# A change to a kernel

A Trainium2 kernel in Tile. Each change is traced through the code before it is run; then its result is given, and at the end why.

## The inputs

From the reference program:

~~~python
kernel_name = 'mk_xattn_seq_d1_seqx_r4_95ed9b'
~~~

The reference program's inputs, by name, type and shape:

~~~text
x: float32 [4, 512, 512]
ctx_2048: float32 [4, 512, 512]
mask_BxS2_bf1: bool [4, 512]
L0_xattn_ln1_w: float32 [512]
L0_xattn_ln1_b: float32 [512]
L0_xattn_q_w: float32 [512, 512]
L0_xattn_q_b: float32 [512]
L0_xattn_k_w: float32 [512, 512]
L0_xattn_k_b: float32 [512]
L0_xattn_v_w: float32 [512, 512]
L0_xattn_v_b: float32 [512]
L0_xattn_cproj_w: float32 [512, 512]
L0_xattn_cproj_b: float32 [512]
L0_xattn_ln2_w: float32 [512]
L0_xattn_ln2_b: float32 [512]
L0_xattn_fc_w: float32 [512, 2048]
L0_xattn_fc_b: float32 [2048]
L0_xattn_proj_w: float32 [2048, 512]
L0_xattn_proj_b: float32 [512]
~~~

## The kernel

This version passes the check below.

~~~python
from contextlib import ExitStack
import numpy as np
import concourse.bass as bass
import concourse.tile as tile
from concourse import mybir
from concourse.bass import ts
from concourse.masks import make_identity
from concourse._compat import with_exitstack
F32 = mybir.dt.float32
U8 = mybir.dt.uint8
AF = mybir.ActivationFunctionType
ALU = mybir.AluOpType
PSUM = bass.MemoryType.PSUM
FMAX = float(np.finfo(np.float32).max)
EPS = 1e-5
P = 128
B, L, D, H = 4, 512, 512, 16
HD = D // H
INNER = 4 * D
NT = L // P
ND = D // P
NG = ND
HG = H // NG
NF = INNER // P
NQ = 4
FQ = NF // NQ
NI = P // HD
NW = B * NG
AHEAD = 3
LAG = 4
WARM = 16
LN1W, LN1B, QB, KB, LN2W, LN2B, FCB = 0, 4, 8, 12, 16, 20, 24
NVEC = 24 + NF
@with_exitstack
def xattn_block(ctx: ExitStack, tc: tile.TileContext, x, encT, mask, q_w, k_w, v_w, c_w, fc_w, p_w, vecs, rows, out):
    nc = tc.nc
    scale = float(np.float32(1.0) / np.sqrt(HD).astype(np.float32))
    const = ctx.enter_context(tc.tile_pool(name="const", bufs=1))
    one = ctx.enter_context(tc.tile_pool(name="one", bufs=1))
    two = ctx.enter_context(tc.tile_pool(name="two", bufs=2))
    kqp = ctx.enter_context(tc.tile_pool(name="kqp", bufs=4))
    five = ctx.enter_context(tc.tile_pool(name="five", bufs=5))
    six = ctx.enter_context(tc.tile_pool(name="six", bufs=6))
    tiles = ctx.enter_context(tc.tile_pool(name="tiles", bufs=4))
    small = ctx.enter_context(tc.tile_pool(name="small", bufs=4))
    ps_sc = ctx.enter_context(tc.tile_pool(name="ps_sc", bufs=1, space=PSUM))
    ps_acc = ctx.enter_context(tc.tile_pool(name="ps_acc", bufs=4, space=PSUM))
    ctx.enter_context(tc.manual_schedule())
    ident = const.tile([P, P], F32, tag="ident", name="ident")
    vec = const.tile([P, NVEC], F32, tag="vec", name="vec")
    row = const.tile([P, 3, D], F32, tag="row", name="row")
    m8 = const.tile([P, B, L], U8, tag="m8", name="m8")
    nhalf = const.tile([P, NT], F32, tag="nhalf", name="nhalf")
    wc = const.tile([P, ND, D], F32, tag="wc", name="wc")
    S = {}
    def acc_tile(name):
        return ps_acc.tile([P, D], F32, tag="acc", name=name)
    def ln_stat(key, t, src):
        if t == 0:
            S["mv", key] = small.tile([P, NT, 2], F32, tag="mv", name=f"mv{key[0]}_{key[1]}")
        st = small.tile([P, 6], F32, tag="st", name=f"st{key[0]}_{key[1]}_{t}")
        nc.vector.bn_stats(st, src)
        nc.vector.bn_aggr(S["mv", key][:, t, :], st)
    def ln_rs(key):
        ve = small.tile([P, NT], F32, tag="ve", name=f"ve{key[0]}_{key[1]}")
        nc.gpsimd.tensor_scalar(ve, S["mv", key][:, :, 1], EPS, 1.0, ALU.add, ALU.mult)
        rs = small.tile([P, NT], F32, tag="rs", name=f"rs{key[0]}_{key[1]}")
        nc.gpsimd.tensor_tensor(rs, ve, nhalf, ALU.pow)
        S["rs", key] = rs
    def ln_norm(key, t, dst, src):
        nc.vector.tensor_scalar(
            dst, src, S["mv", key][:, t, 0:1], S["rs", key][:, t : t + 1], ALU.subtract, ALU.mult
        )
    def ln_turn(key, d, xn, dst):
        w, bi = (LN1W, LN1B) if key[0] == 1 else (LN2W, LN2B)
        tp = acc_tile(f"tp{key[0]}_{key[1]}_{d}")
        for t in range(NT):
            nc.tensor.transpose(tp[:, ts(t, P)], xn[t][:, ts(d, P)], ident)
        wd, bd = vec[:, w + d : w + d + 1], vec[:, bi + d : bi + d + 1]
        if d % 2:
            nc.vector.tensor_scalar(dst[:, d, :], tp, wd, bd, ALU.mult, ALU.add)
        else:
            nc.scalar.activation(dst[:, d, :], tp, AF.Identity, bias=bd, scale=wd)
    def queue(b):
        return nc.gpsimd if b else nc.sync
    def load_enc(b):
        S["eT", b] = one.tile([P, ND, L], F32, tag="encT", name=f"encT_{b}")
        for d in range(ND):
            queue(b).dma_start(out=S["eT", b][:, d, :], in_=encT[b, ts(d, P), :])
    def load_x(b):
        S["xn", b] = [tiles.tile([P, D], F32, tag="xn", name=f"xn1_{b}_{t}") for t in range(NT)]
        for t in range(NT):
            queue(b).dma_start(out=S["xn", b][t], in_=x[b, ts(t, P), :])
    def ln1(b):
        xn = S["xn", b]
        for t in range(NT):
            ln_stat((1, b), t, xn[t])
        ln_rs((1, b))
        for t in range(NT):
            ln_norm((1, b), t, xn[t], xn[t])
    def ln1_turn(b, d):
        if d == 0:
            S["xT", b] = one.tile([P, ND, L], F32, tag="xT", name=f"xT_{b}")
        ln_turn((1, b), d, S["xn", b], S["xT", b])
    def make_mb(b):
        mb = one.tile([P, L], F32, tag="mb", name=f"mb_{b}")
        nc.vector.tensor_scalar(mb, m8[:, b, :], 0.0, FMAX, ALU.is_equal, ALU.mult)
        S["mb", b] = mb
    def load_w(w):
        g = w % NG
        for n, src in (("wk", k_w), ("wq", q_w), ("wv", v_w)):
            S[n, w] = two.tile([P, ND, P], F32, tag=n, name=f"{n}_{w}")
            nc.gpsimd.dma_start(out=S[n, w], in_=src[:, g, :, :])
    def prep_k(w):
        b, g = divmod(w, NG)
        kT = kqp.tile([P, L], F32, tag="kT", name=f"kT_{w}")
        acc = acc_tile(f"acck_{w}")
        for d in range(ND):
            nc.tensor.matmul(acc, S["wk", w][:, d, :], S["eT", b][:, d, :], start=(d == 0), stop=(d == ND - 1))
        nc.scalar.activation(kT, acc, AF.Identity, bias=vec[:, KB + g : KB + g + 1], scale=1.0)
        S["kT", w] = kT
    def prep_q(w):
        b, g = divmod(w, NG)
        qT = kqp.tile([P, L], F32, tag="qT", name=f"qT_{w}")
        acc = acc_tile(f"accq_{w}")
        for d in range(ND):
            nc.tensor.matmul(acc, S["wq", w][:, d, :], S["xT", b][:, d, :], start=(d == 0), stop=(d == ND - 1))
        nc.vector.tensor_scalar(qT, acc, vec[:, QB + g : QB + g + 1], -scale, ALU.add, ALU.mult)
        S["qT", w] = qT
    def prep_v(w):
        b, g = divmod(w, NG)
        v = five.tile([P, NT, P], F32, tag="v", name=f"v_{w}")
        acc = acc_tile(f"accv_{w}")
        for t in range(NT):
            for d in range(ND):
                nc.tensor.matmul(
                    acc[:, ts(t, P)], S["eT", b][:, d, ts(t, P)], S["wv", w][:, d, :],
                    start=(d == 0), stop=(d == ND - 1),
                )
        bias = row[:, 0, ts(g, P)]
        nc.vector.tensor_tensor(
            v, acc.rearrange("p (t f) -> p t f", t=NT), bias[:, None, :].broadcast_to([P, NT, P]), ALU.add
        )
        S["v", w] = v
    def scores(w, qt):
        if qt == 0:
            S["sums", w] = small.tile([P, NT, HG], F32, tag="sums", name=f"sums_{w}")
        qT, kT, sums = S["qT", w], S["kT", w], S["sums", w]
        sc = ps_sc.tile([P, HG, L], F32, tag="sc", name=f"sc_{w}_{qt}")
        for h in range(HG):
            r = slice(h * HD, (h + 1) * HD)
            nc.tensor.matmul(sc[:, h, :], qT[r, ts(qt, P)], kT[r, :], start=True, stop=True)
        ps = []
        for h in range(HG):
            s = six.tile([P, L], F32, tag="s", name=f"s_{w}_{qt}_{h}")
            mn = small.tile([P, 1], F32, tag="mn", name=f"mn_{w}_{qt}_{h}")
            nc.vector.tensor_tensor_reduce(
                out=s, in0=sc[:, h, :], in1=S["mb", w // NG], scale=1.0, scalar=FMAX,
                op0=ALU.add, op1=ALU.min, accum_out=mn,
            )
            nc.scalar.activation(s, s, AF.Exp, bias=mn, scale=-1.0, accum_out=sums[:, qt, h : h + 1])
            ps.append(s)
        S["ps", w, qt] = ps
    def turn(w, qt):
        half, q = divmod(qt, 2)
        if q == 0:
            S["tb", w, half] = two.tile([P, NI, 2, NT, HG, HD], F32, tag="tb", name=f"tb_{w}_{half}")
        tb = S["tb", w, half]
        for h in range(HG):
            nc.vector.transpose(tb[:, :, q, :, h, :].rearrange("p j t q -> p t j q"), S["ps", w, qt][h])
        if q == 0:
            return
        pT = one.tile([P, NI, 2, NT, HG, HD], F32, tag="pT", name=f"pT_{w}_{half}")
        for d in range(NI):
            for i in (0, 2, 1, 3):
                j = (i + d) % NI
                nc.sync.dma_start(out=pT[ts(j, HD), i], in_=tb[ts(i, HD), j])
        S["pT", w, half] = pT
    def over_sums(w, half):
        rs = small.tile([P, 2 * HG], F32, tag="rsum", name=f"rsum_{w}_{half}")
        nc.vector.reciprocal(rs, S["sums", w][:, 2 * half : 2 * half + 2, :].rearrange("p t h -> p (t h)"))
        rr = two.tile([P, 2 * HG, HD], F32, tag="rr", name=f"rr_{w}_{half}")
        nc.vector.tensor_copy(rr, rs[:, :, None].broadcast_to([P, 2 * HG, HD]))
        S["rr", w, half] = rr.rearrange("p a d -> p (a d)")
    def turn_sums(w, half):
        tp = acc_tile(f"tpr_{w}_{half}")
        for q in range(2):
            nc.tensor.transpose(tp[:, ts(q, P)], S["rr", w, half][:, ts(q, P)], ident)
        rb = two.tile([P, 2 * P], F32, tag="rb", name=f"rb_{w}_{half}")
        nc.scalar.copy(rb, tp[:, : 2 * P])
        S["rb", w, half] = rb
    def attend(w, half):
        b, g = divmod(w, NG)
        if g == 0 and half == 0:
            S["oT", b] = one.tile([P, NG, L], F32, tag="oT", name=f"oT_{b}")
        v, pT = S["v", w], S["pT", w, half]
        av = acc_tile(f"av_{w}_{half}")
        for t in range(NT):
            for h in range(HG):
                nc.tensor.matmul(
                    av[ts(h, HD), : 2 * P].rearrange("p (a i q) -> p a i q", a=2, i=NI),
                    v[:, t, ts(h, HD)],
                    pT[:, :, :, t, h, :].rearrange("p i a q -> p a i q"),
                    start=(t == 0), stop=(t == NT - 1),
                )
        nc.vector.tensor_tensor(
            S["oT", b][:, g, ts(half, 2 * P)], av[:, : 2 * P], S["rb", w, half], ALU.mult
        )
    def load_hid(b, ts_):
        for t in ts_:
            S["hid", b, t] = six.tile([P, D], F32, tag="hid", name=f"hid_{b}_{t}")
            nc.gpsimd.dma_start(out=S["hid", b, t], in_=x[b, ts(t, P), :])
        for t in ts_:
            nc.gpsimd.tensor_tensor(S["hid", b, t], S["hid", b, t], row[:, 1, :], ALU.add)
    def cproj(b, t):
        acc = acc_tile(f"accc_{b}_{t}")
        for g in range(NG):
            nc.tensor.matmul(acc, S["oT", b][:, g, ts(t, P)], wc[:, g, :], start=(g == 0), stop=(g == NG - 1))
        h = S["hid", b, t]
        nc.vector.tensor_tensor(h, acc, h, ALU.add)
        ln_stat((2, b), t, h)
    def ln2(b):
        ln_rs((2, b))
        S["yn", b] = [tiles.tile([P, D], F32, tag="xn", name=f"xn2_{b}_{t}") for t in range(NT)]
        for t in range(NT):
            h = S["hid", b, t]
            ln_norm((2, b), t, S["yn", b][t], h)
            nc.gpsimd.tensor_tensor(h, h, row[:, 2, :], ALU.add)
    def ln2_turn(b, d):
        if d == 0:
            S["yT", b] = one.tile([P, ND, L], F32, tag="yT", name=f"yT_{b}")
        ln_turn((2, b), d, S["yn", b], S["yT", b])
    def load_fc(b, f):
        S["fw", b, f] = tiles.tile([P, ND, P], F32, tag="fw", name=f"fw_{b}_{f}")
        nc.gpsimd.dma_start(out=S["fw", b, f], in_=fc_w[:, f, :, :])
    def load_p(b, f):
        S["pw", b, f] = tiles.tile([P, D], F32, tag="pw", name=f"pw_{b}_{f}")
        nc.gpsimd.dma_start(out=S["pw", b, f], in_=p_w[ts(f, P), :])
    def fc(b, f):
        q, k = divmod(f, FQ)
        if f == 0:
            for e in range(FQ - 1):
                load_fc(b, e)
        if f + FQ - 1 < NF:
            load_fc(b, f + FQ - 1)
        if k == 0:
            S["gT", b, q] = two.tile([P, FQ, L], F32, tag="gT", name=f"gT_{b}_{q}")
        acc = acc_tile(f"accf_{b}_{f}")
        for d in range(ND):
            nc.tensor.matmul(acc, S["fw", b, f][:, d, :], S["yT", b][:, d, :], start=(d == 0), stop=(d == ND - 1))
        nc.scalar.activation(
            S["gT", b, q][:, k, :], acc, AF.Gelu_apprx_tanh, bias=vec[:, FCB + f : FCB + f + 1], scale=1.0
        )
        if q == 0:
            load_p(b, f)
    def proj(b, q, t):
        acc = acc_tile(f"accp_{b}_{q}_{t}")
        for k in range(FQ):
            nc.tensor.matmul(
                acc, S["gT", b, q][:, k, ts(t, P)], S["pw", b, q * FQ + k], start=(k == 0), stop=(k == FQ - 1)
            )
        h = S["hid", b, t]
        nc.vector.tensor_tensor(h, acc, h, ALU.add)
        if q == NQ - 1:
            nc.sync.dma_start(out=out[b, ts(t, P), :], in_=h)
        elif t == NT - 1:
            for k in range(FQ):
                load_p(b, (q + 1) * FQ + k)
    CHAIN, TURN = 3.4, 0.5
    def do(fn):
        return [(0.0, fn)]
    def A(w):
        if w >= NW:
            return []
        return do(lambda: load_w(w + 1) if w + 1 < NW else None) + [
            (CHAIN, lambda: prep_k(w)),
            (CHAIN, lambda: prep_q(w)),
            (CHAIN, lambda: prep_v(w)),
        ]
    def C(b):
        return [(CHAIN, lambda t=t: cproj(b, t)) for t in range(NT)]
    def turns1(b):
        return [(TURN, lambda d=d: ln1_turn(b, d)) for d in range(ND)]
    def turns2(b):
        return [(TURN, lambda d=d: ln2_turn(b, d)) for d in range(ND)]
    def FC(b, q):
        return [(CHAIN, lambda f=f: fc(b, f)) for f in range(q * FQ, (q + 1) * FQ)]
    def PJ(b, q):
        return [(CHAIN, lambda t=t: proj(b, q, t)) for t in range(NT)]
    def inputs(b):
        return do(lambda: load_x(b)), do(lambda: load_enc(b)) + do(lambda: ln1(b))
    def run(work, budget=None):
        spent = 0.0
        while work and (budget is None or spent + work[0][0] / 2 <= budget):
            cost, fn = work.pop(0)
            fn()
            spent += cost
        return spent
    load_x(0)
    nc.scalar.dma_start(out=vec, in_=vecs)
    make_identity(nc, ident)
    nc.gpsimd.memset(nhalf, -0.5)
    load_enc(0)
    load_w(0)
    warm = acc_tile("warm")
    for _ in range(WARM):
        nc.tensor.matmul(warm[:, :P], ident, ident, start=True, stop=True)
    nc.sync.dma_start(out=m8, in_=mask[None, :, :].broadcast_to([P, B, L]))
    nc.sync.dma_start(out=row, in_=rows[None, :, :].broadcast_to([P, 3, D]))
    ln1(0)
    make_mb(0)
    load_w(1)
    prep_k(0)
    run(turns1(0))
    prep_q(0)
    first = [[] for _ in range(NW)]
    later = [[] for _ in range(NW)]
    first[0] = [(CHAIN, lambda: prep_v(0))] + A(1) + A(2)
    x1, x2 = inputs(1)
    first[1] = x1 + A(3) + x2 + turns1(1)
    later[1] = A(4)
    first[2] = A(5)
    first[3] = A(6)
    for b in range(1, B):
        w = b * NG
        p = b - 1
        lo, hi = (do(lambda p=p, r=r: load_hid(p, r)) for r in ((0, 1), (2, 3)))
        a3 = A(w + AHEAD)
        p3 = PJ(b - 2, 3) if b > 1 else []
        x1, x2 = inputs(b + 1) if b + 1 < B else ([], [])
        x3 = turns1(b + 1) if b + 1 < B else []
        first[w] = x1 + lo + a3[:-1] + p3 + hi + a3[-1:] + x2 + x3
        later[w] = C(p)
        a3 = A(w + 1 + AHEAD)
        first[w + 1] = do(lambda p=p: ln2(p)) + a3 + turns2(p) + FC(p, 0) + FC(p, 1)
        first[w + 2] = A(w + 2 + AHEAD) + PJ(p, 0) + FC(p, 2)
        f3 = FC(p, 3)
        first[w + 3] = A(w + 3 + AHEAD) + PJ(p, 1) + f3[:2]
        if b + 1 < B:
            first[w + 3] += PJ(p, 2) + f3[2:]
    nc.gpsimd.dma_start(out=wc, in_=c_w)
    for w in range(NW):
        if w and w % NG == 0:
            make_mb(w // NG)
        work, rest = first[w], later[w]
        share = sum(c for c, _ in work + rest) / NT
        due = 0.0
        for qt in range(NT):
            u = w * NT + qt
            ready = u >= LAG and u % 2 == 0
            at = divmod((u - LAG) // 2, 2)
            if ready:
                turn_sums(*at)
            scores(w, qt)
            if ready:
                attend(*at)
            if qt == 2:
                work, rest = work + rest, []
            due += share / 2
            due -= run(work, due)
            turn(w, qt)
            if u % 2 == 1:
                over_sums(w, qt // 2)
            due += share / 2
            due -= run(work, due)
        run(work + rest)
    b = B - 1
    p2, p3 = PJ(b - 1, 2), PJ(b - 1, 3)
    run(p2[:1])
    turn_sums(NW - 1, 0)
    attend(NW - 1, 0)
    run(p2[1:] + f3[2:])
    turn_sums(NW - 1, 1)
    attend(NW - 1, 1)
    load_hid(b, (0, 1))
    run(p3[:2])
    load_hid(b, (2, 3))
    run(C(b))
    ln2(b)
    run(p3[2:])
    run(turns2(b))
    f3 = FC(b, 3)
    run(FC(b, 0) + FC(b, 1) + PJ(b, 0) + FC(b, 2) + PJ(b, 1) + f3[:2] + PJ(b, 2) + f3[2:] + PJ(b, 3))
def kernel(**inputs):
    import concourse.bacc as bacc
    from concourse.bass_utils import run_bass_kernel_spmd
    a = {k.replace("L0_xattn_", ""): np.ascontiguousarray(v) for k, v in inputs.items()}
    def chunks(v):
        return v.reshape(-1, P).T
    def by_partition(w):
        return np.ascontiguousarray(w.reshape(-1, P, w.shape[1]).transpose(1, 0, 2))
    def by_chunk(w):
        return np.ascontiguousarray(w.reshape(-1, P, w.shape[1] // P, P).transpose(1, 2, 0, 3))
    arrays = {
        "x": a["x"],
        "encT": np.ascontiguousarray(a["ctx_2048"].transpose(0, 2, 1)),
        "mask": a["mask_BxS2_bf1"].view(np.uint8),
        "q_w": by_chunk(a["q_w"]),
        "k_w": by_chunk(a["k_w"]),
        "v_w": by_chunk(a["v_w"]),
        "c_w": by_partition(a["cproj_w"]),
        "fc_w": by_chunk(a["fc_w"]),
        "p_w": a["proj_w"],
        "vecs": np.ascontiguousarray(
            np.concatenate([chunks(a[n]) for n in ("ln1_w", "ln1_b", "q_b", "k_b", "ln2_w", "ln2_b", "fc_b")], axis=1)
        ),
        "rows": np.stack([a["v_b"], a["cproj_b"], a["proj_b"]]),
    }
    arrays = {f"{n}_dram": v for n, v in arrays.items()}
    nc = bacc.Bacc("TRN2", target_bir_lowering=False, num_devices=1)
    args = [
        nc.dram_tensor(n, v.shape, mybir.dt.from_np(v.dtype), kind="ExternalInput").ap() for n, v in arrays.items()
    ]
    args.append(nc.dram_tensor("out_dram", (B, L, D), F32, kind="ExternalOutput").ap())
    with tile.TileContext(nc) as tc:
        xattn_block(tc, *args)
    r = run_bass_kernel_spmd(nc, [arrays], core_ids=[0])
    return r.results[0]["out_dram"]
~~~

## The check

Each version is built for the chip and then run in the instruction-level simulator with its race detector on. The run must end, and the outputs must be finite and agree with the reference within bounds. A version can fail by a data race, a semaphore race, a deadlock, NaN or inf, wrong values, a read of memory that it has not written, or a refusal by the build. The simulator fills memory that was never written with NaN and refuses most reads of bytes that still belong to an earlier tile. Tile gives a tile its slot at its first write; tiles of one tag take their slots in the order in which the code first writes them, while other ready work may be reordered; a deadlock over slots is found when the kernel is built.

## Change 1, to the kernel above

~~~diff
--- before.py
+++ after.py
@@ -28,7 +28,8 @@
 NW = B * NG
 AHEAD = 3
 LAG = 4
-WARM = 16
+ON_PE = (0, 3, 6)
+WARM = 32
 LN1W, LN1B, QB, KB, LN2W, LN2B, FCB = 0, 4, 8, 12, 16, 20, 24
 NVEC = 24 + NF
 @with_exitstack
@@ -106,11 +107,12 @@
         mb = one.tile([P, L], F32, tag="mb", name=f"mb_{b}")
         nc.vector.tensor_scalar(mb, m8[:, b, :], 0.0, FMAX, ALU.is_equal, ALU.mult)
         S["mb", b] = mb
-    def load_w(w):
+    def load_w(w, queue=nc.gpsimd, names=("wk", "wq", "wv")):
         g = w % NG
         for n, src in (("wk", k_w), ("wq", q_w), ("wv", v_w)):
-            S[n, w] = two.tile([P, ND, P], F32, tag=n, name=f"{n}_{w}")
-            nc.gpsimd.dma_start(out=S[n, w], in_=src[:, g, :, :])
+            if n in names:
+                S[n, w] = two.tile([P, ND, P], F32, tag=n, name=f"{n}_{w}")
+                queue.dma_start(out=S[n, w], in_=src[:, g, :, :])
     def prep_k(w):
         b, g = divmod(w, NG)
         kT = kqp.tile([P, L], F32, tag="kT", name=f"kT_{w}")
@@ -163,6 +165,19 @@
         S["ps", w, qt] = ps
     def turn(w, qt):
         half, q = divmod(qt, 2)
+        if 2 * w + half in ON_PE:
+            if q == 0:
+                S["pT", w, half] = one.tile([P, 2, NT, HG, P], F32, tag="pT", name=f"pT_{w}_{half}")
+            for h in range(HG):
+                tp = acc_tile(f"tpp_{w}_{qt}_{h}")
+                for t in range(NT):
+                    nc.tensor.transpose(tp[:, ts(t, P)], S["ps", w, qt][h][:, ts(t, P)], ident)
+                o = S["pT", w, half][:, q, :, h, :]
+                if h % 2:
+                    nc.vector.tensor_copy(o, tp.rearrange("p (t q) -> p t q", t=NT))
+                else:
+                    nc.scalar.copy(o, tp.rearrange("p (t q) -> p t q", t=NT))
+            return
         if q == 0:
             S["tb", w, half] = two.tile([P, NI, 2, NT, HG, HD], F32, tag="tb", name=f"tb_{w}_{half}")
         tb = S["tb", w, half]
@@ -197,12 +212,13 @@
         av = acc_tile(f"av_{w}_{half}")
         for t in range(NT):
             for h in range(HG):
-                nc.tensor.matmul(
-                    av[ts(h, HD), : 2 * P].rearrange("p (a i q) -> p a i q", a=2, i=NI),
-                    v[:, t, ts(h, HD)],
-                    pT[:, :, :, t, h, :].rearrange("p i a q -> p a i q"),
-                    start=(t == 0), stop=(t == NT - 1),
-                )
+                o = av[ts(h, HD), : 2 * P]
+                if 2 * w + half in ON_PE:
+                    o, p = o.rearrange("p (a q) -> p a q", a=2), pT[:, :, t, h, :]
+                else:
+                    o = o.rearrange("p (a i q) -> p a i q", a=2, i=NI)
+                    p = pT[:, :, :, t, h, :].rearrange("p i a q -> p a i q")
+                nc.tensor.matmul(o, v[:, t, ts(h, HD)], p, start=(t == 0), stop=(t == NT - 1))
         nc.vector.tensor_tensor(
             S["oT", b][:, g, ts(half, 2 * P)], av[:, : 2 * P], S["rb", w, half], ALU.mult
         )
@@ -220,6 +236,8 @@
         nc.vector.tensor_tensor(h, acc, h, ALU.add)
         ln_stat((2, b), t, h)
     def ln2(b):
+        for f in range(FQ - 1):
+            load_fc(b, f)
         ln_rs((2, b))
         S["yn", b] = [tiles.tile([P, D], F32, tag="xn", name=f"xn2_{b}_{t}") for t in range(NT)]
         for t in range(NT):
@@ -238,9 +256,6 @@
         nc.gpsimd.dma_start(out=S["pw", b, f], in_=p_w[ts(f, P), :])
     def fc(b, f):
         q, k = divmod(f, FQ)
-        if f == 0:
-            for e in range(FQ - 1):
-                load_fc(b, e)
         if f + FQ - 1 < NF:
             load_fc(b, f + FQ - 1)
         if k == 0:
@@ -288,7 +303,7 @@
     def PJ(b, q):
         return [(CHAIN, lambda t=t: proj(b, q, t)) for t in range(NT)]
     def inputs(b):
-        return do(lambda: load_x(b)), do(lambda: load_enc(b)) + do(lambda: ln1(b))
+        return do(lambda: load_x(b)), do(lambda: ln1(b)), do(lambda: load_enc(b)) + turns1(b)
     def run(work, budget=None):
         spent = 0.0
         while work and (budget is None or spent + work[0][0] / 2 <= budget):
@@ -300,8 +315,9 @@
     nc.scalar.dma_start(out=vec, in_=vecs)
     make_identity(nc, ident)
     nc.gpsimd.memset(nhalf, -0.5)
+    load_w(0, nc.sync, ("wk",))
     load_enc(0)
-    load_w(0)
+    load_w(0, nc.sync, ("wq", "wv"))
     warm = acc_tile("warm")
     for _ in range(WARM):
         nc.tensor.matmul(warm[:, :P], ident, ident, start=True, stop=True)
@@ -315,24 +331,28 @@
     prep_q(0)
     first = [[] for _ in range(NW)]
     later = [[] for _ in range(NW)]
-    first[0] = [(CHAIN, lambda: prep_v(0))] + A(1) + A(2)
-    x1, x2 = inputs(1)
-    first[1] = x1 + A(3) + x2 + turns1(1)
+    x1, x2, x3 = inputs(1)
+    first[0] = [(CHAIN, lambda: prep_v(0))] + A(1) + x1 + A(2)
+    first[1] = x2 + A(3) + x3
     later[1] = A(4)
     first[2] = A(5)
     first[3] = A(6)
     for b in range(1, B):
         w = b * NG
         p = b - 1
+        x1, x2, x3 = inputs(b + 1) if b + 1 < B else ([], [], [])
         lo, hi = (do(lambda p=p, r=r: load_hid(p, r)) for r in ((0, 1), (2, 3)))
         a3 = A(w + AHEAD)
         p3 = PJ(b - 2, 3) if b > 1 else []
-        x1, x2 = inputs(b + 1) if b + 1 < B else ([], [])
-        x3 = turns1(b + 1) if b + 1 < B else []
-        first[w] = x1 + lo + a3[:-1] + p3 + hi + a3[-1:] + x2 + x3
+        first[w - 1] += x1
+        if b + 1 < B:
+            first[w] = x2 + lo + a3[:-1] + p3 + hi + a3[-1:] + x3
+            p3 = []
+        else:
+            first[w] = lo + a3[:-1] + p3[:2] + hi + a3[-1:]
+            p3 = p3[2:]
         later[w] = C(p)
-        a3 = A(w + 1 + AHEAD)
-        first[w + 1] = do(lambda p=p: ln2(p)) + a3 + turns2(p) + FC(p, 0) + FC(p, 1)
+        first[w + 1] = do(lambda p=p: ln2(p)) + A(w + 1 + AHEAD) + p3 + turns2(p) + FC(p, 0) + FC(p, 1)
         first[w + 2] = A(w + 2 + AHEAD) + PJ(p, 0) + FC(p, 2)
         f3 = FC(p, 3)
         first[w + 3] = A(w + 3 + AHEAD) + PJ(p, 1) + f3[:2]
~~~

### Trace

1. The hunks, in order.
 - Constants: `ON_PE = (0, 3, 6)`; `WARM` goes from 16 to 32.
 - `load_w`: a queue argument and a list of names; tags wk, wq, wv in `two` (2 slots each).
 - `turn`: a PE branch for halves 0, 3 and 6. It uses tag "acc" (4 PSUM slots), tag "pT" in `one` (1 slot) with shape [P,2,NT,HG,P], and reads "s".
 - `attend`: a second view of pT.
 - `ln2`/`fc`: the first three `load_fc` calls move, tag "fw" (4 slots).
 - `inputs`: now gives three parts.
 - Start: weights 0 come on the sync queue.
 - Work lists: `load_x`, `ln1`, `load_enc` and `PJ(b-2,3)` move.

2. Constants. 32 matmuls write `warm[:, :P]`, each with start=True, on one engine. They read ident, which `make_identity` fills earlier. No buffer grows.

3. `load_w`. Is any tile missing for w=0? `("wk",)` and then `("wq","wv")` cover all three names, so each S entry exists before `prep_k(0)`, `prep_q(0)` and `prep_v(0)`. The sync engine may issue plain loads. The default `nc.gpsimd` is evaluated after `nc = tc.nc`. For slots, `load_w(2)` sits in A(1), after `prep_v(0)` in code, so wk_0, wq_0 and wv_0 all have their readers issued by then. Nothing is lost here.

4. `turn` on PE: shapes and values. For each t, `tp[:, ts(t, P)]` receives the transpose of `ps[h][:, ts(t, P)]`, so partition = key within block t and free = query. The tile tp is [128,512] fp32, which is 2 KiB and one bank. The four transposes fill disjoint columns, and nothing accumulates. Copies run on vector (odd h) and scalar (even h), both of which may read PSUM. The target `pT[:, q, :, h, :]` is [P,4,128], the same as the rearranged tp. pT holds 2*4*4*128*4 = 16384 bytes, as the old shape 4*2*4*4*32*4 does. The values are sound.

5. `attend` operand. `pT[:, :, t, h, :]` is [P,2,128] and the output `p (a q)` with a=2 is [32,2,128]. The keys on partitions match `v[:, t, ts(h, HD)]`. The column order a, q is the query order, which the other branch also produces through (a, i, q). This closes.

6. Slot order of "pT". Let k = 2*w+half and u = 4*w+qt. Half k covers u=2k and u=2k+1. The line `at = divmod((u - LAG) // 2, 2)` with `LAG = 4` puts attend(k) at u=2k+4, so attend(k-1) comes at u=2k+2, after both turns of half k. Only one pT slot exists (`one`, bufs=1). In the DMA branch the first write of pT(k) is at the end of turn(2k+1), on the sync queue. It waits for attend(k-1), while PE, vector and scalar hold nothing for it, because tb has two slots. What does the PE branch hold while it waits?

7. First trip, k=0. pT_0 is first written at u=0 and has no predecessor. The copies run and the acc slots come free. pT_1 goes by DMA at u=3 and waits for attend(0) at u=4. Does attend(0) need anything behind pT_1? It needs v_0, rb and one acc slot, and no acc holder waits for pT_1. It runs. pT_2 goes by DMA at u=5 and waits for attend(1) at u=6, which reads pT_1, already filled. It is fine too.

8. Middle trip, k=3 (w=1, half=1). turn(1,2) runs at u=6 and takes the PE branch:
 - tpp_1_2_0 to tpp_1_2_3 are first written by the transposes, four tiles of tag "acc", which has 4 slots.
 - Each tile's only reader is a copy into `S["pT", 1, 1]`.
 - pT_1_1 gets its slot at its first write, the h=0 scalar copy. The slot belongs to pT_1_0 (k=2).
 - pT_1_0 is last read by attend(1,0), issued when (u-4)//2 = 2, so u=8.

9. Can attend(1,0) run before those copies? Its first write is to `av = acc_tile(...)`, an acc tile. It also reads rb_1_0, which comes from `turn_sums(1, 0)` with its own acc tile, tpr_1_0. Both are written after the four tpp tiles in code, and a tag's tiles are first written in code order. The tpp tiles fill the whole acc ring, and none is released without a copy into pT_1_1. So the cycle is:
 - pT_1_1 needs the slot of pT_1_0;
 - that slot needs attend(1,0);
 - attend(1,0) needs an acc slot;
 - an acc slot needs a tpp copy;
 - a tpp copy needs pT_1_1.
 
10. Could reordering of ready work break it? Only if tpr_1_0 and av_1_0 took acc slots ahead of tpp_1_2_3, and the tag order excludes that. If tiles before the four are still live, the ring is only tighter. Even the next tile after them, tpp_1_3_0 or a prep chain's acc, already cannot be placed. The work lists change nothing, since every `run` between u=6 and u=8 only adds more acc users. The cycle stands on every schedule.

11. "s" tag, briefly. The PE branch reads four of six s tiles before the next scores in code. It makes no extra cycle of its own.

12. `ln2` and `fc`. Are fw slots free when `load_fc(b, 0..2)` is called? For p=1 at first[9], fw_0_15 was last read in first[7]. For p=2 at first[13], fw_1_15 was read in first[11]. For b=3, `f3[2:]` runs before `ln2(b)`. fc(b,0) then loads 3, with four slots in all. It is in order.

13. Work lists. `load_x(1)` in first[0] reuses the xn slots of batch 0, whose `turns1(0)` is already issued. `load_x(2)` in first[3] follows turns1(1) in first[1]. `ln2(0)` in first[5] follows turns1(2) in first[4]. `load_x(3)` in first[7] follows turns2(0). `load_enc(1)` comes after A(3), the last reader of encT_0; `load_enc(2)` follows A(7) likewise. For b=3, `p3[:2]` comes before `hi`, and `p3[2:]` comes before FC(2,0) and FC(2,1), so gT_1_3 frees before gT_2_1 is written. hid has six slots: four of batch 1 plus two. These hold.

14. Weighing. The moves of loads and projections are orderly, and the PE transposes compute the right layout. The fault is that the PE branch first writes pT one turn earlier and from PSUM tiles, with one pT slot and attention lagging four steps. At w=1, qt=2 all four acc slots wait on a pT slot that only a later acc user can free. It is certain on every schedule, and being over slots it should be found while building. The forecast is a deadlock.

Verdict before the run: it deadlocks (chance of passing: 4 in 100).

### Result

The version deadlocked.

~~~text
DeadlockException: Deadlock detected!
Tile pT_1_1_739 (needed by I-745, InstTensorCopy from kernel.py::179) is waiting for a slot of tag 'pT' of pool 'one' (bufs=1); all of that tag's slots are held by pT_1_0_612.
Tile wq_6_886 (needed by I-887, InstDMACopy from kernel.py::115) is waiting for a slot of tag 'wq' of pool 'two' (bufs=2); all of that tag's slots are held by wq_4_564, wq_5_728.
Tile accq_4_786 (needed by I-787, InstMatmult from kernel.py::129) is waiting for a slot of tag 'acc' of pool 'ps_acc' (bufs=4); all of that tag's slots are held by tpp_1_2_0_740, tpp_1_2_1_746, tpp_1_2_2_752, tpp_1_2_3_758.
If the tiles on a line above must be live at the same time, raise bufs= for their tag or give some of them another tag.
  line 435, in kernel: with tile.TileContext(nc) as tc:
~~~

## Trying a fix

Steps 8 and 9 found this: pT_1_1 waits for pT_1_0's slot while tpp_1_2_0 to tpp_1_2_3 hold all four acc slots. Half 6 would repeat it. A repair can give PE halves another slot; idle tag "tb" matches pT's 16384 bytes, so SBUF does not grow.

~~~diff
--- before.py
+++ after.py
@@ -168,5 +168,5 @@
         if 2 * w + half in ON_PE:
             if q == 0:
-                S["pT", w, half] = one.tile([P, 2, NT, HG, P], F32, tag="pT", name=f"pT_{w}_{half}")
+                S["pT", w, half] = two.tile([P, 2, NT, HG, P], F32, tag="tb", name=f"pT_{w}_{half}")
             for h in range(HG):
                 tp = acc_tile(f"tpp_{w}_{qt}_{h}")
~~~

Half 3 at u=6 can take the slot of half 0 or that of tb_0_1, whose DMAs at u=3 into pT wait for nothing. Half 6 at u=12 can take that of half 3 or that of tb_2_0, read at u=9. Halves 2, 5 and 8 follow attend(0), attend(3) and attend(6) in code, so every wait for a "tb" slot points backward. The risk is a second fault hidden in the moved work lists; their slot orders hold on a recount, which makes a pass likely. Chance of passing: 90 in 100.

The patched version passed the check.

The run confirms the slot order with PE halves under "tb"; the patched version was not run on a chip. The patch cures the fault and keeps the whole change. A PE half now keeps one of the two "tb" slots until its attend. "wait for nothing" is too wide: the DMAs of `tb_0_1` wait for its transposes, though for no attend. No run tested the other hunks alone.

## Why change 1 failed

The deciding rule is the check's: a slot is given at first write, and tiles of one tag are first written in code order. Before the change, `turn` put its transposes into the two-slot "tb", and only the DMAs behind them waited for "pT". That wait held no acc tile, so the attend that frees "pT" could still get one.

On a chip. The build stops while the instructions are being ordered, so no program exists and nothing reaches a chip.

The trace in hindsight. The forecast of a deadlock was right, by the right cause, and steps 8 and 9 decided it. Step 10 foresaw that "a prep chain's acc" could be a tile left waiting; it was that of `prep_q(4)`. Step 7's clearance of half 0 agrees with the message, in which the waiting pT tile is that of half 3. The closures on slots of fw, gT, hid, xn and encT in steps 12 and 13 get support from the pass of the patched version, which keeps those lists.

To carry over. When a step that wrote its result through SBUF is moved to PSUM tiles copied into a tile whose tag may have no free slot, check whether the reader that frees a slot comes later in code and needs, itself or through its inputs, a tile of the same PSUM tag. Count the PSUM tiles held at that point against `bufs`.
